# A change to a kernel

A Trainium2 kernel in Tile for eight cores. Each change is traced through the code before it is run; then its result is given, and at the end why.

## The inputs

From the reference program:

~~~python
kernel_name = 'mk_seq_preln_d1_jaxref_r4_bfd567'
~~~

The reference program's inputs, by name, type and shape, before any split over the cores:

~~~text
L0_attn_x: bfloat16 [2, 2048, 512]
L0_attn_CQ_w: bfloat16 [128, 512]
L0_attn_CQ_b: bfloat16 [128]
L0_attn_CQC_w: bfloat16 [0, 128]
L0_attn_CQC_b: bfloat16 [0]
L0_attn_CQR_w: bfloat16 [128, 512]
L0_attn_CQR_b: bfloat16 [128]
L0_attn_CKV_w: bfloat16 [128, 512]
L0_attn_CKV_b: bfloat16 [128]
L0_attn_CKR_w: bfloat16 [128, 512]
L0_attn_CKR_b: bfloat16 [128]
L0_attn_CKC_w: bfloat16 [0, 128]
L0_attn_CKC_b: bfloat16 [0]
L0_attn_CV_w: bfloat16 [128, 128]
L0_attn_CV_b: bfloat16 [128]
L0_attn_OUT_w: bfloat16 [512, 128]
L0_attn_OUT_b: bfloat16 [512]
L0_ffn_gate_w: bfloat16 [8, 512]
L0_ffn_w1: bfloat16 [8, 512, 352]
L0_ffn_w2: bfloat16 [8, 352, 512]
L0_ffn_w3: bfloat16 [8, 512, 352]
L0_ffn_sw1: bfloat16 [512, 352]
L0_ffn_sw2: bfloat16 [352, 512]
L0_ffn_sw3: bfloat16 [512, 352]
~~~

## The kernel

This version passes the check below. Parts that the changes do not touch are left out, as marked.

~~~python
import numpy as np
from contextlib import ExitStack
import concourse.bass as bass
from concourse import mybir
from concourse.masks import make_identity
F = mybir.dt.float32
B = mybir.dt.bfloat16
E = mybir.EngineType
A = mybir.ActivationFunctionType
ALU = mybir.AluOpType
AX = mybir.AxisListType
GROUP = [list(range(8))]
H = 352
HP = 384
CAP = 64
I32 = mybir.dt.int32
SHIFT = 296.0
BOUND2 = 350464.0
NORM2 = 900.0
FORCE = 0
def input_shard_spec():
    return {"L0_attn_x": ("core_a", ("core_b", "hbm"), None)}
def rope_tables():
    inv = 1.0 / 10000.0 ** (np.arange(0, 128, 2, dtype=np.float32) / np.float32(128))
    ang = np.arange(2048, dtype=np.float32)[None, :] * inv.astype(np.float32)[:, None]
    ang = np.concatenate([ang, ang], 0).astype(np.float64)
    sign = np.where(np.arange(128) < 64, -1.0, 1.0)[:, None]
    return np.stack([np.cos(ang), np.sin(ang) * sign], 1).astype(np.float32)
def kernel(tc, ins, outs):
# ... lines 30 to 36 left out
    SYNC = mybir.DependencyInfo(mybir.DependencyClass.Sync, mybir.DependencyReason.DATA)
    def after(later, earlier):
        tc.add_manual_dep(later.ins, earlier.ins.name, SYNC, reason="order")
    with ExitStack() as es:
        sb = es.enter_context(tc.sbuf_pool(name="sb", bufs=1))
        wk = es.enter_context(tc.sbuf_pool(name="wk", bufs=2))
        pS = es.enter_context(tc.psum_pool(name="pS", bufs=2))
        pA = es.enter_context(tc.psum_pool(name="pA", bufs=1))
        pH = es.enter_context(tc.psum_pool(name="pH", bufs=3))
        xs = sb.tile([128, 4, 512], B, name="xs")
        xv = g["x"][0].rearrange("(j p) d -> p j d", p=128)
        for j in (0, 2):
            nc.sync.dma_start(out=xs[:, j : j + 2, :], in_=xv[:, j : j + 2, :])
        wnat = sb.tile([128, 3, 512], B, name="wnat", tag="t_wnat")
        for i, n in enumerate(("CKR_w", "CQR_w", "CKV_w")):
            nc.sync.dma_start(out=wnat[:, i, :], in_=g[n][:, :])
        zer = sb.tile([128, 512], B, name="zer")
        nc.vector.memset(zer[:], 0.0)
        mhalf = sb.tile([128, 1], F, name="mhalf")
        nc.vector.memset(mhalf[:], -0.5)
        ones = sb.tile([1, 128], B, name="ones")
        nc.vector.memset(ones[:], 1.0)
        warm = sb.tile([128, 2], F, name="warm")
        nc.scalar.activation(warm[:, 0:1], mhalf[:], A.Gelu)
        ident = sb.tile([128, 128], B, name="ident")
        make_identity(nc, ident[:])
        cs = sb.tile([128, 2, 512], F, name="cs", tag="t_cs")
        nc.gpsimd.dma_start(out=cs[:], in_=tab[:, :].rearrange("p (t s) -> p t s", t=2)[:, :, bass.ds(sh0, 512)])
        rows = sb.tile([1, 1024], B, name="rows")
        for i, n in enumerate(("CKR_b", "CQR_b", "CKV_b", "CV_b")):
            nc.sync.dma_start(out=rows[:, 128 * i : 128 * i + 128], in_=g[n].rearrange("(o p) -> o p", o=1))
        cvn = sb.tile([128, 128], B, name="cvn")
        nc.sync.dma_start(out=cvn[:], in_=g["CV_w"][:, :])
        nc.sync.dma_start(out=rows[:, 512:1024], in_=g["OUT_b"].rearrange("(o p) -> o p", o=1))
        own = sb.tile([128, 4, 128], B, name="own")
        nc.sync.dma_start(out=own[:], in_=g["OUT_w"].rearrange("(k p) c -> p k c", p=128))
        gwn = sb.tile([8, 512], B, name="gwn")
        nc.sync.dma_start(out=gwn[:], in_=g["gate_w"][:, :])
        Va = sb.tile([128, 8, 4, 32], B, name="Va")
        QT = sb.tile([128, 8, 512], B, name="QT")
        KT = sb.tile([128, 8, 512], B, name="KT")
        nc.vector.memset(KT[:, 0:4], 0.0)
        nc.vector.memset(QT[:, 0:4], 0.0)
        def norm(src, dst):
            st = wk.tile([128, 6], F, name="st")
            mv = wk.tile([128, 2], F, name="mv")
            rs = wk.tile([128, 1], F, name="rs")
            nc.vector.bn_stats(st[:], src)
            nc.vector.bn_aggr(mv[:], st[:])
            nc.vector.tensor_scalar(rs[:], mv[:, 1:2], 1e-5, None, op0=ALU.add)
            p = nc.gpsimd.tensor_tensor(rs[:], rs[:], mhalf[:], op=ALU.pow)
            nc.vector.tensor_scalar(dst, src, mv[:, 0:1], rs[:], op0=ALU.subtract, op1=ALU.mult)
            return p
        def tr(n):
            return pH.tile([128, n, 128], B, name="tr", tag="h")
        dummy = pA.tile([128, 512], F, name="dummy", tag="acc")
        def keep_busy(n, rhs):
            for _ in range(n):
                nc.tensor.matmul(dummy[:], zer[:, 0:128], rhs, start=True, stop=True)
        keep_busy(10, zer[:])
        wT = sb.tile([128, 5, 4, 128], B, name="wT", tag="t_wT")
# ... lines 98 to 106 left out
        xnT = sb.tile([128, 4, 512], B, name="xnT", tag="t_xnT")
        for j in range(4):
            xn = wk.tile([128, 512], B, name="xn")
# ... lines 110 to 118 left out
        bp = pH.tile([128, 5], F, name="bp", tag="h")
# ... lines 120 to 124 left out
        bias = sb.tile([128, 5], F, name="bias")
        nc.scalar.copy(bias[:], bp[:])
        cvT = sb.tile([128, 128], B, name="cvT")
# ... lines 128 to 130 left out
        cvb = sb.tile([128, 128], F, name="cvb")
        t = pH.tile([128, 128], F, name="pcvb", tag="h")
        nc.tensor.matmul(t[:], ones[:], rows[:, 384:512], start=True, stop=True)
        nc.scalar.copy(cvb[:], t[:])
        def proj(pool, tag, i):
            p = pool.tile([128, 512], F, name="pp", tag=tag)
            for k in range(4):
                nc.tensor.matmul(p[:], wT[:, i, k], xnT[:, k], start=k == 0, stop=k == 3)
            return p
        hm = sb.tile([128, 8], B, name="hm")
# ... lines 141 to 143 left out
        qk = sb.tile([128, 2, 512], B, name="qk")
        gelus = []
        ckv = sb.tile([128, 512], B, name="ckv")
        for i in range(2):
            pp = proj(pS, "s", i)
            tt = wk.tile([128, 2, 512], F, name="tt", tag="big")
# ... lines 150 to 156 left out
        vs = sb.tile([128, 8, 4, 32], B, name="vs")
        nc.gpsimd.memset(vs[:, :, :, 16:32], 0.0)
        nc.gpsimd.memset(vs[:, :, :, 16:17], 1.0)
        pv = pH.tile([128, 4, 128], F, name="pv", tag="h")
# ... lines 161 to 165 left out
        sq = sb.tile([128, 2, 512], B, name="sq")
# ... lines 167 to 169 left out
        w1 = sb.tile([128, 9, 4, HP], B, name="w1")
        w3 = sb.tile([128, 9, 4, HP], B, name="w3")
        w2 = sb.tile([128, 9, 3, 512], B, name="w2")
# ... lines 173 to 188 left out
        tri = sb.tile([128, 128], B, name="tri")
        nc.gpsimd.memset(tri[:], 1.0)
        nc.gpsimd.affine_select(out=tri[:], in_=tri[:], pattern=[[1, 128]], compare_op=ALU.is_gt, fill=0.0, base=0, channel_multiplier=-1)
        causal = sb.tile([128, 128], B, name="causal")
        nc.gpsimd.tensor_tensor(causal[:], tri[:], ident[:], op=ALU.add)
        slot = sb.tile([128, 128], F, name="slot")
        nc.gpsimd.iota(slot[:], pattern=[[1, 128]], base=-128, channel_multiplier=0, allow_small_or_imprecise_dtypes=True)
        slotb = sb.tile([128, 128], B, name="slotb")
        nc.gpsimd.tensor_copy(slotb[:], slot[:])
        owT = sb.tile([128, 4, 128], B, name="owT")
        gT = sb.tile([128, 4, 8], B, name="gT")
        ob = sb.tile([128, 512], B, name="ob")
        identf = sb.tile([128, 128], F, name="identf")
# ... lines 202 to 204 left out
        ao = sb.tile([128, 4, 8, 16], B, name="ao")
        mx = sb.tile([128, 3], F, name="mx")
        fl = sb.tile([1, 8], F, name="fl")
        ints = sb.tile([1, 8], I32, name="ints")
        flg = sb.tile([128, 3], F, name="flg")
        allf = sb.tile([128, 8, 3], F, name="allf")
        CORE = [E.PE, E.Activation, E.DVE, E.Pool]
        tail_mask = sb.tile([128, 128], F, name="tail_mask")
        nc.gpsimd.memset(tail_mask[:], 0.0)
        nc.gpsimd.affine_select(out=tail_mask[:], in_=tail_mask[:], pattern=[[-1, 128]], compare_op=ALU.is_ge, fill=-3e38, base=0, channel_multiplier=1)
        def true_max():
            m = wk.tile([128, 32, 32], B, name="rowmax", tag="big")
            nc.vector.memset(m[:], 0.0)
            keep = wk.tile([128, 1], F, name="keep")
            nc.vector.memset(keep[:], 1.0)
            nc.gpsimd.affine_select(out=keep[:], in_=keep[:], pattern=[[0, 1]], compare_op=ALU.not_equal, fill=0.0, base=-16, channel_multiplier=1)
            nc.gpsimd.affine_select(out=keep[:], in_=keep[:], pattern=[[0, 1]], compare_op=ALU.not_equal, fill=0.0, base=-80, channel_multiplier=1)
            for b in range(2):
                for qt in range(16):
                    c = 16 * b + qt
                    nk = (qt + 1) * 128
                    part = wk.tile([128, 6], F, name="part")
                    q = Qv[64 * b : 64 * b + 16, qt // 4, qt % 4, :]
                    for n, k0 in enumerate(range(0, nk, 512)):
                        w = min(512, nk - k0)
                        p = pS.tile([128, 2, 512], F, name="s", tag="s")
                        nc.tensor.matmul(p[:, 0, 0:w], q, KT[64 * b : 64 * b + 16, k0 // 512, 0:w], start=True, stop=True)
                        if k0 + w == nk:
                            d = wk.tile([128, 128], F, name="diag")
                            nc.vector.tensor_tensor(d[:], p[:, 0, w - 128 : w], tail_mask[:], op=ALU.add)
                            nc.vector.tensor_reduce(part[:, 5:6], d[:], axis=AX.X, op=ALU.max)
                            w -= 128
                        if w:
                            nc.vector.tensor_reduce(part[:, n : n + 1], p[:, 0, 0:w], axis=AX.X, op=ALU.max)
                        else:
                            nc.vector.tensor_copy(part[:, n : n + 1], part[:, 5:6])
                    nn = -(-nk // 512)
                    nc.vector.tensor_copy(part[:, nn : nn + 1], part[:, 5:6])
                    nc.vector.tensor_reduce(m[:, c, 16:17], part[:, 0 : nn + 1], axis=AX.X, op=ALU.max, negate=True)
            for i in range(4):
                t = pH.tile([128, 4, 128], B, name="mT", tag="h")
                for b in range(2):
                    for q in range(4):
                        nc.tensor.transpose(t[64 * b : 64 * b + 32, q], m[:, 16 * b + 4 * i + q], ident[:])
                for r in (0, 64):
                    nc.vector.scalar_tensor_tensor(
                        QT[r : r + 32, i], QT[r : r + 32, i], keep[r : r + 32], t[r : r + 32].rearrange("p q f -> p (q f)"), op0=ALU.mult, op1=ALU.add)
        tasks = []
        class Task:
            def __init__(self, eng, cost, fn, deps=(), acq=(), rel=(), prio=0.0, mode="f"):
                self.eng, self.cost, self.fn, self.mode, self.prio = eng, cost, fn, mode, prio
                self.deps = [d for d in deps if d is not None]
                self.acq, self.rel, self.end, self.slots = acq, rel, None, {}
                tasks.append(self)
        T = Task
        def copier(cost, dst, src, deps, acq=(), rel=(), prio=0.0):
            t = T("AV", cost, None, deps, acq, rel, prio)
            t.fn = lambda: (nc.vector.tensor_copy if t.eng == "V" else nc.scalar.copy)(dst(), src())
            return t
        sizes = {"s": 2, "a": 1, "h": 3, "pt": 4, "xc": 2, "gs": 8, "gg": 4, "yb": 1, "sw": 2, "allr": 2}
        def emit_in_order():
            for t in tasks:
                if t.fn:
                    t.fn()
            tasks.clear()
        def emit_scheduled():
            rings = {k: [] for k in sizes}
            free = {"P": 0.0, "A": 0.0, "V": 0.0, "G": 0.0}
            mode = "f"
            left = list(enumerate(tasks))
            while left:
                cands = []
                for n, t in left:
                    if any(d.end is None for d in t.deps):
                        continue
                    start = 0.0
                    ok = True
                    for k in t.acq:
                        ring = rings[k]
                        if len(ring) >= sizes[k]:
                            r = ring[len(ring) - sizes[k]]
                            if r[0] is None:
                                ok = False
                                break
                            start = max(start, r[0] + 0.2)
                    if not ok:
                        continue
                    for e in ("A", "V") if t.eng == "AV" else (t.eng,):
                        at = start
                        for d in t.deps:
                            at = max(at, d.end + (0.0 if d.eng is None else 0.06 if d.eng == e == "P" else 0.13 if d.eng == e else 0.2 if d.eng == "P" else 0.17))
                        if e:
                            at = max(at, free[e])
                        cands.append((at, n, t, e))
                assert cands, [(t.eng, t.acq) for _, t in left[:20]]
                first = min(c[0] for c in cands)
                near = [c for c in cands if c[0] <= first + 0.02]
                start, n, t, e = min(near, key=lambda c: (c[2].prio, c[1]))
                if t.eng == "AV":
                    both = [c for c in cands if c[2] is t]
                    start, e = min((c[0] + t.cost[c[3] == "V"], c[3]) for c in both)
                    t.eng, t.cost = e, t.cost[e == "V"]
                    start -= t.cost
                cost = t.cost
                if t.eng == "P" and t.mode != mode:
                    cost += 0.1
                    mode = t.mode
                t.end = start + cost
                if t.eng:
                    free[t.eng] = t.end
                for k in t.acq:
                    slot = [None]
                    rings[k].append(slot)
                    t.slots[k] = slot
                for owner, k in t.rel:
                    owner.slots[k][0] = t.end
                if t.fn:
                    t.fn()
                left.remove((n, t))
            tasks.clear()
        start_of, here, su = {}, {}, []
        oTs = [wk.tile([128, 2, 128], B, name="oT", bufs=4) for _ in range(4)]
        def attention(j):
            fill = bool(here)
            pr = 10 * j + 5
            d = {}
            lo = lambda kt: max(0, -(-(kt - j) // 4))
            groups, kt = [], 0
            while kt < 13 + j:
                n = {4: 1, 3: 1, 2: 2, 1: 4}[4 - lo(kt)]
                groups.append(list(range(kt, min(kt + n, 13 + j))))
                kt += n
            def unit(g, kts):
                i0 = lo(kts[0])
                na = 4 - i0
                n = len(kts)
                def S():
                    st = d["s", g] = pS.tile([128, 2, 512], F, name="s", tag="s")
                    sv = st[:, :, 0 : n * na * 128].rearrange("p b (n f) -> p b n f", n=n)
                    if fill and j < 1:
                        w = 256 if j == 0 else 256
                        for b in range(2):
                            nc.tensor.matmul(st[:, b, 0:w], zer[64 * b : 64 * b + 64, 0:128], zer[64 * b : 64 * b + 64, 0:w], start=True, stop=True)
                    for q, kt in enumerate(kts):
                        for b in range(2):
                            nc.tensor.matmul(
                                sv[:, b, q], Kv[64 * b : 64 * b + 64, kt // 4, kt % 4, :], Qv[64 * b : 64 * b + 64, i0:4, j, :], start=True, stop=True)
                def X():
                    pt = d["p", g] = wk.tile([128, 2, n, na, 128], B, name="pt", bufs=4)
                    nc.scalar.activation(pt[:].rearrange("p b n a f -> p b (n a f)"), d["s", g][:, :, 0 : n * na * 128], A.Exp, scale=0.25)
                def M(q):
                    pt = d["p", g]
                    if fill:
                        nc.vector.tensor_tensor(pt[:, :, q, 0], pt[:, :, q, 0], causal[:, None, :].to_broadcast([128, 2, 128]), op=ALU.mult)
                        return
                    nc.gpsimd.affine_select(
                        out=pt[:, :, q, 0], in_=pt[:, :, q, 0], pattern=[[0, 2], [1, 128]], compare_op=ALU.is_ge, fill=0.0, base=0, channel_multiplier=-1)
                def V():
                    if g == 0:
                        d["a"] = pA.tile([128, 2, 128], F, name="acc", tag="acc")
# ... lines 365 to 388 left out
        Ar = sb.tile([128, 4, 8, 16], B, name="Ar")
        x1 = sb.tile([128, 4, 512], F, name="x1")
        xh = sb.tile([128, 4, 512], B, name="xh", tag="t_cs")
        xhT = sb.tile([128, 4, 4, 128], B, name="xhT", tag="t_wT")
        sel = sb.tile([128, 4, 8, CAP], B, name="sel", tag="t_xnT")
        swT = sb.tile([128, 4, 4, 128], B, name="swT", tag="t_wnat")
        res = sb.tile([128, 4, 512], B, name="res")
        allr = sb.tile([128, 2, 8, 512], B, name="allr")
        tps = sb.tile([128, 4, 8, 1], B, name="tps")
        cbs = sb.tile([128, 4, 8, 1], B, name="cbs")
        ov = sb.tile([128, 4, 8], F, name="ov")
        base = sb.tile([128, 5, 8], F, name="base")
        nc.gpsimd.memset(base[:, 0], 0.0)
        hot = sb.tile([128, 8], F, name="hot")
        hs_ = sb.tile([128, 4], F, name="hs_")
        flh = sb.tile([1, 8], F, name="flh")
        names = sb.tile([1, 8], F, name="names")
        nc.gpsimd.iota(names[:], pattern=[[1, 8]], base=0, channel_multiplier=0, allow_small_or_imprecise_dtypes=True)
        onesq = sb.tile([128, 128], B, name="onesq")
        nc.gpsimd.memset(onesq[:], 1.0)
        def setup(dep):
            d = {}
            def P1():
                d["o"] = pH.tile([128, 4, 128], B, name="tr", tag="h")
                for k in range(4):
                    nc.tensor.transpose(d["o"][:, k], own[:, k], ident[:])
            def P2():
                d["g"] = pH.tile([128, 4, 8], B, name="tg", tag="h")
                for k in range(4):
                    nc.tensor.transpose(d["g"][:, k], gwn[:, k * 128 : (k + 1) * 128], ident[0:8, 0:8])
            def P3():
                d["b"] = pH.tile([128, 512], F, name="pob", tag="h")
                nc.tensor.matmul(d["b"][:], ones[:], rows[:, 512:1024], start=True, stop=True)
# ... lines 422 to 426 left out
        def norms(dep):
            d = {}
            def P():
                nb = d["nb"] = pH.tile([128, 2, 8, 4], F, name="nb", tag="h")
                for i in range(2):
                    for j in range(4):
                        nc.tensor.matmul(nb[:, i, :, j], sq[:, i, j * 128 : j * 128 + 128], hm[:], start=True, stop=True)
            a = T("G", 2.2, lambda: nc.gpsimd.tensor_tensor(sq[:], qk[:], qk[:], op=ALU.mult), [dep], prio=90)
            p = T("P", 0.25, P, [a], ["h"], prio=90)
            return T("V", 0.25, lambda: nc.vector.tensor_reduce(flg[:, 0:2], d["nb"][:].rearrange("p i s j -> p i (s j)"), axis=AX.X, op=ALU.max), [p], rel=[(p, "h")], prio=90)
        def verdict(dep):
            d = {}
            def P():
                d["t"] = pH.tile([1, 3, 128], F, name="mt", tag="h")
                for i in range(3):
                    nc.tensor.transpose(d["t"][:, i], mx[:, i : i + 1], identf[:])
            def V1():
                nc.vector.tensor_reduce(fl[:, 0:3], d["t"][:], axis=AX.X, op=ALU.max)
            def V2():
                nc.vector.tensor_tensor(fl[:, 3:4], fl[:, 0:1], fl[:, 1:2], op=ALU.mult)
                nc.vector.tensor_scalar(fl[:, 4:6], fl[:, 0:2], NORM2, None, op0=ALU.is_gt)
            def V3():
                nc.vector.scalar_tensor_tensor(fl[:, 3:4], fl[:, 3:4], BOUND2, fl[:, 2:3], op0=ALU.is_gt, op1=ALU.max)
            def V4():
                nc.vector.tensor_reduce(fl[:, 0:1], fl[:, 3:6], axis=AX.X, op=ALU.max)
            t = T("V", 0.2, lambda: nc.vector.tensor_reduce(mx[:], allf[:].rearrange("p r f -> p f r"), axis=AX.X, op=ALU.max), [dep], prio=230)
# ... lines 453 to 457 left out
        def post(j, at_done, base_done=None, fresh=True):
            pr = 10 * j + 6
            d = {}
            def P1():
                d["o"] = pH.tile([128, 2, 2, 2, 32], B, name="ot", tag="h")
                for i in range(2):
                    nc.tensor.transpose(d["o"][:, i].rearrange("p b r c -> p (b r c)"), oTs[j][:, i], ident[:])
            def V1():
                o = d["o"]
                rd = wk.tile([128, 2, 2, 2, 1], F, name="rd")
                nc.vector.reciprocal(rd[:], o[:, :, :, :, 16:17])
                for b in range(2):
                    nc.vector.tensor_tensor(
                        ao[:, j, 4 * b : 4 * b + 4].rearrange("p (h r) c -> p h r c", h=2), o[:, :, b, :, 0:16],
                        rd[:, :, b].to_broadcast([128, 2, 2, 16]), op=ALU.mult)
            def G1():
                with tc.collective(replica_groups=GROUP, shared_outs=[Ar[:, j]], sems=1) as cc:
                    n = cc.remote_dma_broadcast_einops(Ar[:, j], ao[:, j], remote_sem=cc.sems[0], rearrange="R P S F -> S P R F")
                    cc.wait_inc(cc.sems[0], n, acquire=[Ar[:, j]])
            def P2():
                d["t"] = pH.tile([128, 1, 128], B, name="tr", tag="h")
                nc.tensor.transpose(d["t"][:, 0], Ar[:, j].rearrange("p r c -> p (r c)"), ident[:])
            def V2():
                d["at"] = wk.tile([128, 128], B, name="at")
                i = nc.vector.tensor_copy(d["at"][:], d["t"][:, 0])
                if fresh:
                    load_weights(i, *{0: (5, 6), 1: (7,)}.get(j, ()))
            def P3():
                d["p"] = pH.tile([128, 512], F, name="o", tag="h")
                nc.tensor.matmul(d["p"][:], d["at"][:], owT[:].rearrange("p k c -> p (k c)"), start=True, stop=True)
            def V3():
                nc.vector.tensor_add(x1[:, j], d["p"][:], x1[:, j])
                st = wk.tile([128, 6], F, name="st")
                mv = d["mv"] = wk.tile([128, 2], F, name="mv")
                rs = d["rs"] = wk.tile([128, 1], F, name="rs")
                nc.vector.bn_stats(st[:], x1[:, j])
                nc.vector.bn_aggr(mv[:], st[:])
                nc.vector.tensor_scalar(rs[:], mv[:, 1:2], 1e-5, None, op0=ALU.add)
            def G3():
                nc.gpsimd.tensor_tensor(d["rs"][:], d["rs"][:], mhalf[:], op=ALU.pow)
            def V4():
                nc.vector.tensor_scalar(xh[:, j], x1[:, j], d["mv"][:, 0:1], d["rs"][:], op0=ALU.subtract, op1=ALU.mult)
            def P4():
                d["t4"] = pH.tile([128, 4, 128], B, name="tr", tag="h")
                for k in range(4):
                    nc.tensor.transpose(d["t4"][:, k], xh[:, j, k * 128 : (k + 1) * 128], ident[:])
            def P5():
                d["lg"] = pH.tile([128, 8], F, name="lg", tag="h")
                for k in range(4):
                    nc.tensor.matmul(d["lg"][:], xhT[:, j, k], gT[:, k], start=k == 0, stop=k == 3)
            def A5():
                d["sg"] = wk.tile([128, 8], F, name="sg")
                nc.scalar.activation(d["sg"][:], d["lg"][:], A.Tanh, scale=0.5)
            def V5():
                l = wk.tile([128, 8], F, name="l")
                m8 = wk.tile([128, 8], F, name="m8")
                d["ms"] = wk.tile([128, 8], B, name="ms")
                nc.vector.tensor_copy(l[:], d["lg"][:])
                nc.vector.max(m8[:], l[:])
                nc.vector.tensor_scalar(d["ms"][:], l[:], m8[:, 1:2], None, op0=ALU.is_ge)
            def P6():
                d["ps"] = pH.tile([128, 2, 8], F, name="ps", tag="h")
                nc.tensor.matmul(d["ps"][:, 0], tri[:], d["ms"][:], start=True, stop=True)
                nc.tensor.matmul(d["ps"][:, 1], onesq[:], d["ms"][:], start=True, stop=True)
            def V6():
                tp = tps[:, j]
                nc.vector.scalar_tensor_tensor(tp[:, :, 0], d["ms"][:], -128.0, d["ps"][:, 0], op0=ALU.mult, op1=ALU.add)
                nc.vector.tensor_scalar(ov[:, j], d["ps"][:, 1], -float(CAP), 0.0, op0=ALU.add, op1=ALU.max)
                nc.vector.tensor_tensor(
                    sel[:, j], slotb[:, None, 0:CAP].to_broadcast([128, 8, CAP]), tp.to_broadcast([128, 8, CAP]), op=ALU.is_equal)
            def V7():
                sg = d["sg"]
                dn = wk.tile([128, 1], F, name="dn")
                nc.vector.scalar_tensor_tensor(sg[:], sg[:], 1.0, d["ms"][:], op0=ALU.add, op1=ALU.mult)
                nc.vector.tensor_reduce(dn[:], sg[:], axis=AX.X, op=ALU.add)
                nc.vector.tensor_scalar(dn[:], dn[:], 2e-20, 0.8, op0=ALU.add, op1=ALU.mult)
                nc.vector.reciprocal(dn[:], dn[:])
                nc.vector.tensor_scalar(cbs[:, j, :, 0], sg[:], dn[:], None, op0=ALU.mult)
            def G7():
                d["sw"] = wk.tile([128, 8, CAP], B, name="sw")
                nc.gpsimd.tensor_tensor(d["sw"][:], sel[:, j], cbs[:, j].to_broadcast([128, 8, CAP]), op=ALU.mult)
                nc.gpsimd.tensor_tensor(base[:, j + 1], base[:, j], ov[:, j], op=ALU.add)
            p1 = T("P", 0.13, P1, [at_done], ["h"], prio=pr)
# ... lines 541 to 550 left out
            p4 = T("P", 0.22, P4, [v4], ["h"], prio=pr)
            v4b = copier((0.48, 0.33), lambda: xhT[:, j], lambda: d["t4"][:], [p4], rel=[(p4, "h")], prio=pr)
            p5 = T("P", 0.1, P5, [v4b], ["h"], prio=pr)
            a5 = T("A", 0.06, A5, [p5], prio=pr)
            v5 = T("V", 0.54, V5, [p5, a5], rel=[(p5, "h")], prio=pr)
            p6 = T("P", 0.06, P6, [v5], ["h"], prio=pr)
            v6 = T("V", 0.81, V6, [p6], rel=[(p6, "h")], prio=pr)
            v7 = T("V", 0.94, V7, [v6, a5], prio=pr)
            g7 = T("G", 1.15, G7, [v7], ["sw"], prio=pr + 60)
            d.update(xhT=v4b, sel=v6, swd=g7, v7=v7)
            return d
        def routed(j, d, selv, y_extra, out, pr, wready=None, spare=False, deps=(), before=()):
            pool, tag, hk = (pS, "s", "s") if spare else (pH, "h", "h")
            r = {}
            def xc():
                if "xc" not in r:
                    r["xc"] = allr[:, 0, 0:4].rearrange("p k (e s) -> p k e s", e=8) if spare else wk.tile([128, 4, 8, CAP], B, name="xc", tag="big")
                return r["xc"]
            def ybt():
                if "yb" not in r:
                    r["yb"] = allr[:, 0, 4:8] if spare else wk.tile([128, 4, 512], B, name="yb", bufs=1)
                return r["yb"]
            sT = allr[:, 1, 0].rearrange("p (c t) -> p c t", c=4) if spare else swT[:, j]
            first = None
            gots = []
            def gather(k):
                def P():
                    r["gp", k] = pool.tile([128, 8, CAP], F, name="gp", tag=tag)
                    nc.tensor.matmul(r["gp", k][:].rearrange("p e s -> p (e s)"), xh[:, j, k * 128 : (k + 1) * 128], selv().rearrange("p e s -> p (e s)"), start=True, stop=True)
                p = T("P", 0.27, P, [d["sel"]] + list(deps), [hk] + (["xc"] if k == 0 else []), prio=pr)
                c = copier((0.48, 0.6), lambda: xc()[:, k], lambda: r["gp", k][:], [p], rel=[(p, hk)], prio=pr)
                return p, c
            for k in range(4):
                p, c = gather(k)
                first = first or p
                gots.append(c)
            def hidden(e):
                def P():
                    hu = r["hu", e] = pool.tile([128, 2, 3, CAP], F, name="hs", tag=tag)
                    for v, w in enumerate((w1, w3)):
                        for ht in range(3):
                            for k in range(4):
                                nc.tensor.matmul(hu[:, v, ht], w[:, e, k, ht * 128 : ht * 128 + 128], xc()[:, k, e], start=k == 0, stop=k == 3)
                def A1():
                    r["th", e] = allr[:, 1, 1, 0 : 3 * CAP].rearrange("p (t s) -> p t s", t=3) if spare else wk.tile([128, 3, CAP], B, name="ths")
                    nc.scalar.activation(r["th", e][:], r["hu", e][:, 0], A.Tanh, scale=0.5)
                def V1():
                    hu = r["hu", e]
                    gg = r["g", e] = allr[:, 1, 2 + e % 4, 0 : 3 * CAP].rearrange("p (t s) -> p t s", t=3) if spare else wk.tile([128, 3, CAP], B, name="gs", bufs=8)
                    nc.vector.scalar_tensor_tensor(gg[:], r["th", e][:], 1.0, hu[:, 0], op0=ALU.add, op1=ALU.mult)
                    nc.vector.tensor_tensor(gg[:], gg[:], hu[:, 1], op=ALU.mult)
                p = T("P", 0.8, P, gots + ([wready[e]] if wready and wready.get(e) else []), [hk] if spare else [hk, "gs"], prio=pr)
                a = T("A", 0.21, A1, [p], prio=pr)
                return p, T("V", 0.67, V1, [a], rel=[(p, hk)], prio=pr)
            parts = 2 if j == 3 and not spare else 1
            outs_ = [[] for _ in range(parts)]
            for c in range(4):
                pair = [hidden(2 * c), hidden(2 * c + 1)]
                if c == 1:
                    def PT():
                        r["t"] = pool.tile([128, 4, 128], B, name="tr", tag=tag)
                        for k in range(4):
                            nc.tensor.transpose(r["t"][:, k], d["sw"][:, 2 * k : 2 * k + 2].rearrange("p e s -> p (e s)"), ident[:])
                    pt_ = T("P", 0.26, PT, [d["swd"]], [hk], prio=pr)
                    ct = copier((0.48, 0.33), lambda: sT, lambda: r["t"][:], [pt_], rel=[(pt_, hk)] + ([(d["swd"], "sw")] if d["swd"].slots is not None and "sw" in d["swd"].acq else []), prio=pr)
                def down(lo, w, c=c, pair=pair):
                    def P():
                        ys = r["ys", c, lo] = pool.tile([128, w], F, name="ys", tag=tag)
                        for ht in range(3):
                            sz = 96 if ht == 2 else 128
                            for q in range(2):
                                nc.tensor.matmul(ys[64 * q : 64 * q + 64], r["g", 2 * c + q][0:sz, ht], w2[0:sz, 2 * c + q, ht, lo : lo + w], start=ht == 0, stop=ht == 2)
                    p = T("P", 0.8 * w / 512, P, [pair[0][1], pair[1][1]], [hk] + (["yb"] if c == 0 and lo == 0 and not spare else []),
                          rel=[] if spare or lo + w < 512 else [(pair[0][0], "gs"), (pair[1][0], "gs")], prio=pr + (lo > 0), mode="c")
                    return p, copier((0.27 + 0.21 * (w // 512), 0.33 + 0.27 * (w // 512)), lambda: ybt()[:, c, lo : lo + w], lambda: r["ys", c, lo][:], [p], rel=[(p, hk)], prio=pr)
# ... lines 626 to 630 left out
            def PY(lo, w):
                y = r["y", lo] = pool.tile([128, w], F, name="y", tag=tag)
                ex = y_extra()
                for n, (gg, q, ht) in enumerate(ex):
                    sz = 96 if ht == 2 else 128
                    nc.tensor.matmul(y[:], gg[0:sz, q], w2[0:sz, 8, ht, lo : lo + w], start=n == 0, stop=False)
                for c in range(4):
                    nc.tensor.matmul(y[:], sT[:, c], ybt()[:, c, lo : lo + w], start=c == 0 and not ex, stop=c == 3)
            extra_rel = d.get("gg_rel", []) if not spare else []
            ends, last = [], None
            for n in range(parts):
                w = 512 // parts
                py = last = T("P", 0.27 * (4 if spare else 7) / parts, (lambda lo=n * w: PY(lo, w)), outs_[n] + [ct, last] + (d.get("shared", []) if not spare else []) + list(before), [hk],
                              rel=([] if spare else [(firsty, "yb"), (first, "xc")]) + extra_rel if n == parts - 1 else [], prio=pr)
                ends.append(T("V", 0.62 / parts + (0.05 if parts > 1 else 0), (lambda lo=n * w: out(r["y", lo], lo, w)), [py], rel=[(py, hk)], prio=pr))
            return ends
        def moe(j, d, final, wready=None, before=()):
# ... lines 648 to 650 left out
            def half(hts):
                m = len(hts)
                r = {}
                def P():
                    hu = r["hu"] = pH.tile([128, 2, 2, 128], F, name="hu", tag="h")
                    for q, ht in enumerate(hts):
                        for v, w in enumerate((w1, w3)):
                            for k in range(4):
                                nc.tensor.matmul(hu[:, v, q], w[:, 8, k, ht * 128 : ht * 128 + 128], xhT[:, j, k], start=k == 0, stop=k == 3)
                def A1():
                    r["th"] = wk.tile([128, 2, 128], B, name="th")
                    nc.scalar.activation(r["th"][:, 0:m], r["hu"][:, 0, 0:m], A.Tanh, scale=0.5)
                def V1():
                    hu, th = r["hu"], r["th"]
                    gg = wk.tile([128, 2, 128], B, name="gg", bufs=4)
                    nc.vector.scalar_tensor_tensor(gg[:, 0:m], th[:, 0:m], 1.0, hu[:, 0, 0:m], op0=ALU.add, op1=ALU.mult)
                    nc.vector.scalar_tensor_tensor(gg[:, 0:m], gg[:, 0:m], 0.5, hu[:, 1, 0:m], op0=ALU.mult, op1=ALU.mult)
                    for q, ht in enumerate(hts):
                        sh.append((gg, q, ht))
                p = T("P", 0.55 * m, P, [d["xhT"]], ["h", "gg"], prio=pr)
                a = T("A", 0.06 + 0.1 * m, A1, [p], prio=pr)
                v = T("V", 0.27 + 0.265 * m, V1, [a], rel=[(p, "h")], prio=pr)
                d["shared"].append(v)
                d["gg_rel"].append((p, "gg"))
            half((0, 1))
            half((2,))
            return routed(j, d, lambda: sel[:, j], lambda: sh, lambda y, lo, w: final(j, y, lo, w), pr, wready, before=before)
        def spill(pd, norms_done):
            pr = 112
            r = {}
            g7 = pd[3]["swd"]
            u = wk.tile([128, 2, 4, 8], F, name="u8")
            v = wk.tile([128, 2, 4, 1], F, name="v8")
            hb = hot[:, None, :].to_broadcast([128, 4, 8])
            def V1():
                nc.vector.tensor_reduce(hs_[:, 0:1], base[:, 4], axis=AX.X, op=ALU.max)
                nc.vector.tensor_reduce(hs_[:, 1:2], base[:, 4], axis=AX.X, op=ALU.add)
            def V2():
                nc.vector.tensor_scalar(hot[:], base[:, 4], hs_[:, 0:1], None, op0=ALU.is_ge)
                nc.vector.tensor_scalar(hs_[:, 2:3], hs_[:, 1:2], hs_[:, 0:1], None, op0=ALU.is_gt)
                nc.vector.scalar_tensor_tensor(u[:, 0], tps[:, :, :, 0], -float(CAP), base[:, 0:4], op0=ALU.is_ge, op1=ALU.mult)
            def V4():
                nc.vector.scalar_tensor_tensor(hs_[:, 3:4], hs_[:, 0:1], 0.0, flg[:, 2:3], op0=ALU.is_gt, op1=ALU.is_gt)
            def G4():
                nc.gpsimd.tensor_tensor(hot[:], hot[:], hs_[:, 3:4].to_broadcast([128, 8]), op=ALU.mult)
                nc.gpsimd.tensor_tensor(flh[:], hot[0:1], names[:], op=ALU.mult)
                nc.gpsimd.tensor_tensor(u[:, 0], u[:, 0], tps[:, :, :, 0], op=ALU.add)
                nc.gpsimd.tensor_tensor(u[:, 0], u[:, 0], hb, op=ALU.mult)
                nc.gpsimd.tensor_tensor(u[:, 1], cbs[:, :, :, 0], hb, op=ALU.mult)
            def V5():
                nc.vector.tensor_reduce(hs_[0:1, 3:4], flh[:], axis=AX.X, op=ALU.add)
                nc.vector.tensor_reduce(v[:, :, :, 0], u[:], axis=AX.X, op=ALU.add)
                nc.vector.tensor_copy(ints[:, 2:3], hs_[0:1, 3:4])
                s2 = r["s2"] = wk.tile([128, 2, 4, CAP], B, name="s2", tag="pt", bufs=4)
                nc.vector.tensor_tensor(
                    s2[:, 0], slotb[:, None, 128 - CAP : 128].to_broadcast([128, 4, CAP]), v[:, 0].to_broadcast([128, 4, CAP]), op=ALU.is_equal)
            def G5():
                s2 = r["s2"]
                nc.gpsimd.tensor_tensor(s2[:, 1], s2[:, 0], v[:, 1].to_broadcast([128, 4, CAP]), op=ALU.mult)
                with tc.collective(replica_groups=GROUP, shared_outs=[allf[:]], sems=1) as cc:
                    n = cc.remote_dma_broadcast_einops(allf[:], flg[:], remote_sem=cc.sems[0], repeat="R p f -> S p R f")
                    cc.wait_inc(cc.sems[0], n, acquire=[allf[:]])
            def P6():
                r["e"] = nc.values_load(ints[0:1, 2:3], engines=[E.PE], min_val=0, max_val=7)
                gp = r["gp"] = pS.tile([128, 4, CAP], F, name="gp2", tag="s")
                for k in range(4):
                    for j in range(4):
                        nc.tensor.matmul(gp[:, k], xh[:, j, k * 128 : (k + 1) * 128], r["s2"][:, 0, j], start=j == 0, stop=j == 3)
            def V6():
                r["x2"] = wk.tile([128, 4, CAP], B, name="x2", tag="pt", bufs=4)
                nc.vector.tensor_copy(r["x2"][:], r["gp"][:])
            def P7():
                r["t2"] = pS.tile([CAP, 4, 128], B, name="t2", tag="s")
                for j in range(4):
                    nc.tensor.transpose(r["t2"][:, j], r["s2"][:, 1, j], ident[:])
            def A7():
                r["sT"] = wk.tile([CAP, 4, 128], B, name="sT", tag="pt", bufs=4)
                nc.scalar.copy(r["sT"][:], r["t2"][:])
            def P8(q):
                if q == 0:
                    r["hu"] = pS.tile([128, 2, 512], F, name="hu2", tag="s")
                for k in range(4):
                    nc.tensor.matmul(r["hu"][0:CAP, q, 0:H], r["x2"][:, k], (w1, w3)[q][:, bass.ds(r["e"], 1), k, 0:H].rearrange("p o h -> p (o h)"), start=k == 0, stop=k == 3)
            def A8():
                r["g2"] = wk.tile([CAP, 2, 512], B, name="g2", tag="pt", bufs=4)
                nc.scalar.activation(r["g2"][:, 1, 0:H], r["hu"][0:CAP, 0, 0:H], A.Tanh, scale=0.5)
            def V8():
                g2, hu = r["g2"], r["hu"]
                nc.vector.scalar_tensor_tensor(g2[:, 0, 0:H], g2[:, 1, 0:H], 1.0, hu[0:CAP, 0, 0:H], op0=ALU.add, op1=ALU.mult)
                nc.vector.tensor_tensor(g2[:, 0, 0:H], g2[:, 0, 0:H], hu[0:CAP, 1, 0:H], op=ALU.mult)
            def P9():
                r["t3"] = pS.tile([128, 3, CAP], B, name="t3", tag="s")
                for ht in range(3):
                    sz = 96 if ht == 2 else 128
                    nc.tensor.transpose(r["t3"][0:sz, ht], r["g2"][:, 0, ht * 128 : ht * 128 + sz], ident[0:CAP, 0:CAP])
            def A9():
                r["gT2"] = wk.tile([128, 3, CAP], B, name="gT2", tag="pt", bufs=4)
                nc.scalar.copy(r["gT2"][:, 0:2], r["t3"][:, 0:2])
                nc.scalar.copy(r["gT2"][0:96, 2], r["t3"][0:96, 2])
            def P10():
                r["y2"] = pS.tile([128, 512], F, name="y2", tag="s")
                for ht in range(3):
                    sz = 96 if ht == 2 else 128
                    nc.tensor.matmul(r["y2"][0:CAP], r["gT2"][0:sz, ht], w2[0:sz, bass.ds(r["e"], 1), ht].rearrange("p o d -> p (o d)"), start=ht == 0, stop=ht == 2)
            def A10():
                r["yb"] = wk.tile([CAP, 512], B, name="yb2", tag="pt", bufs=4)
                nc.scalar.copy(r["yb"][:], r["y2"][0:CAP])
            def P11(j):
                r["o", j] = pS.tile([128, 512], F, name="y3", tag="s")
                nc.tensor.matmul(r["o", j][:], r["sT"][:, j], r["yb"][:], start=True, stop=True)
            v1 = T("V", 0.15, V1, [g7], prio=pr)
            v2 = T("V", 0.45, V2, [v1], prio=pr)
            v3 = T("V", 0.1, lambda: nc.vector.scalar_tensor_tensor(flg[:, 2:3], hs_[:, 0:1], float(CAP), hs_[:, 2:3], op0=ALU.is_gt, op1=ALU.max), [v2], prio=pr)
# ... lines 764 to 787 left out
        def final(j, y, lo=0, w=512):
            adds[j] = adds.get(j, 0) + w
            nc.vector.tensor_add((res if adds[j] > 512 else x1)[:, j, lo : lo + w], y[:], x1[:, j, lo : lo + w])
        def send(j, store, parts=1):
            w = 512 // parts
            dst = [allr[:, j % 2, :, n * w : n * w + w] for n in range(parts)]
            with tc.collective(replica_groups=GROUP, shared_outs=dst, sems=parts) as cc:
                inc = [
                    cc.remote_dma_broadcast_einops(dst[n], res[:, j, n * w : n * w + w], remote_sem=cc.sems[n], repeat="R p f -> S p R f")
                    for n in range(parts)]
                for n in range(parts):
                    cc.wait_inc(cc.sems[n], inc[n], acquire=[dst[n]])
            for n in range(parts):
                store.dma_start(
                    out=out.rearrange("b (i j p) d -> j p (b i) d", j=4, p=128)[j, :, :, n * w : n * w + w], in_=dst[n])
        def base_row(j):
            nc.vector.tensor_tensor(x1[:, j], xs[:, j], ob[:], op=ALU.add)
        keep_busy(6, zer[:])
        with tc.manual_schedule(engines={E.PE, E.Activation, E.DVE, E.Pool, E.SP}):
# ... lines 807 to 817 left out
            def spread(x, i):
                def fn():
                    a, b = (KT[64:80, i], KT[0:16, 4 + i]) if x == "K" else (Qv[64:80, 0:4, i, :], Qv[0:16, 4:8, i, :])
                    c = nc.vector.tensor_copy(a, b)
                    if (x, i) == ("Q", 0):
                        load_weights(c, 2, 3, 4)
                here[x, i] = T("V", 0.25, fn, [arr[x]], prio=-1 if i == 0 else 1 + i)
# ... lines 825 to 828 left out
            for j in range(4):
# ... lines 830 to 833 left out
                if j == 0:
                    su[:] = setup(start_of["first"])
                b = T("V", 0.6, (lambda j=j: base_row(j)), [su[0]], prio=80 + j)
                pd[j] = post(j, done, b)
                wready.update({e: pd[j]["w"] for e in {0: (5, 6), 1: (7,)}.get(j, ())})
            for j in range(4):
                if j == 3:
# ... lines 841 to 845 left out
            for j in range(4):
                gs_ = T("G", 0.8, (lambda j=j: send(j, nc.sync, len(fin[j]))), fin[j] + [sp[j], prev, start_of["att"]], prio=200)
                prev = T(None, 3.2, None, [gs_])
            emit_scheduled()
            rare = nc.values_load(ints[0:1, 0:1], engines=CORE + [E.SP], min_val=0, max_val=1)
            with tc.If(rare > (0 if not FORCE else -1)):
                true_max()
                adds.clear()
                su.clear()
                for j in range(4):
                    base_row(j)
                    d = post(j, attention(j), fresh=False)
                    moe(j, d, final)
                    emit_in_order()
                    s2 = wk.tile([128, 8, CAP], B, name="sel2", tag="pt", bufs=4)
                    sw2 = wk.tile([128, 8, CAP], B, name="sw2", tag="pt", bufs=4)
# ... lines 862 to 864 left out
                    z = T(None, 0.0, None)
                    routed(j, {"sel": z, "swd": z, "sw": sw2}, lambda: s2[:], lambda: [], lambda y, lo, w: final(j, y, lo, w), 0, spare=True)
                    emit_in_order()
                    send(j, nc.scalar)
~~~

## The check

Each version is built for the chip and then run in the instruction-level simulator with its race detector on. The run must end, and the outputs must be finite and agree with the reference within bounds. A version can fail by a data race, a semaphore race, a deadlock, NaN or inf, wrong values, a read of memory that it has not written, or a refusal by the build. The simulator fills memory that was never written with NaN and refuses most reads of bytes that still belong to an earlier tile. Tile gives a tile its slot at its first write; tiles of one tag take their slots in the order in which the code first writes them, while other ready work may be reordered; a deadlock over slots is found when the kernel is built.

## Change 1, to the kernel above

~~~diff
--- before.py
+++ after.py
@@ -1,3 +1,4 @@
+import re
 import numpy as np
 from contextlib import ExitStack
 import concourse.bass as bass
@@ -17,7 +18,26 @@
 SHIFT = 296.0
 BOUND2 = 350464.0
 NORM2 = 900.0
-FORCE = 0
+ORDER = """
+3 4 11 12 15 13 5 50 7 16 46 18 14 V47 V51 21 17 19 24 20 9 22 25 6 8 28 43 23 26 31 29 161 105 35 32 27 36
+30 73 33 34 37 76 38 V39 74 44 80 77 81 53 83 78 54 75 84 79 86 55 82 52 89 87 93 85 90 88 96 91 94 45 48 V49
+97 100 98 220 92 101 95 57 126 127 99 129 130 102 103 58 60 V104 132 106 136 133 61 128 131 134 137 107 139
+140 142 135 138 62 145 108 141 63 143 146 10 144 64 V65 149 152 66 241 150 156 147 67 68 110 153 69 148 242
+154 157 151 111 182 243 155 113 158 70 159 183 114 185 A160 115 244 162 186 245 188 189 191 163 192 249 184
+246 187 164 116 190 195 117 251 198 196 199 V250 247 193 V118 119 V252 201 194 V248 120 121 197 71 202 204
+208 166 205 209 122 167 200 123 203 169 211 215 170 212 72 216 269 206 213 291 253 207 217 210 214 292 A270
+218 171 172 A254 293 A219 173 A174 221 124 175 258 222 176 255 259 177 256 223 178 260 257 263 264 179 125
+266 261 265 267 268 225 A262 226 228 229 271 273 230 274 276 275 A272 277 281 231 282 278 232 A233 279 283
+234 284 235 V280 236 301 285 A302 319 286 V320 237 294 238 287 295 296 297 239 A288 299 289 V300 A298 180 240
+303 391 290 341 A304 323 392 305 342 393 394 324 343 325 306 308 395 313 309 314 307 310 315 316 311 317 326
+318 334 A312 327 335 396 331 328 336 397 332 321 333 329 337 V322 A330 349 351 399 V338 400 353 A350 428 A352
+347 A354 401 A429 339 A348 355 356 340 363 366 181 364 357 423 403 365 367 424 368 344 345 480 402 425 358
+346 359 373 405 404 374 360 361 375 371 406 369 V372 A362 A370 407 376 377 408 426 378 381 382 409 384 V427
+385 383 386 420 410 412 421 422 481 387 482 379 430 V388 414 413 A380 V431 415 432 389 V433 487 390 450 437
+434 438 V451 444 489 483 439 435 447 445 436 448 446 449 456 459 457 466 460 458 461 469 467 468 416 470 471
+417 418 491 454 462 442 484 A455 V443 472 A463 419 452 A473 440 485 A453 464 486 474 A441 V465 476 V475 477
+478 479 493
+"""
 def input_shard_spec():
     return {"L0_attn_x": ("core_a", ("core_b", "hbm"), None)}
 def rope_tables():
@@ -261,66 +281,17 @@
             t = T("AV", cost, None, deps, acq, rel, prio)
             t.fn = lambda: (nc.vector.tensor_copy if t.eng == "V" else nc.scalar.copy)(dst(), src())
             return t
-        sizes = {"s": 2, "a": 1, "h": 3, "pt": 4, "xc": 2, "gs": 8, "gg": 4, "yb": 1, "sw": 2, "allr": 2}
         def emit_in_order():
             for t in tasks:
                 if t.fn:
                     t.fn()
             tasks.clear()
         def emit_scheduled():
-            rings = {k: [] for k in sizes}
-            free = {"P": 0.0, "A": 0.0, "V": 0.0, "G": 0.0}
-            mode = "f"
-            left = list(enumerate(tasks))
-            while left:
-                cands = []
-                for n, t in left:
-                    if any(d.end is None for d in t.deps):
-                        continue
-                    start = 0.0
-                    ok = True
-                    for k in t.acq:
-                        ring = rings[k]
-                        if len(ring) >= sizes[k]:
-                            r = ring[len(ring) - sizes[k]]
-                            if r[0] is None:
-                                ok = False
-                                break
-                            start = max(start, r[0] + 0.2)
-                    if not ok:
-                        continue
-                    for e in ("A", "V") if t.eng == "AV" else (t.eng,):
-                        at = start
-                        for d in t.deps:
-                            at = max(at, d.end + (0.0 if d.eng is None else 0.06 if d.eng == e == "P" else 0.13 if d.eng == e else 0.2 if d.eng == "P" else 0.17))
-                        if e:
-                            at = max(at, free[e])
-                        cands.append((at, n, t, e))
-                assert cands, [(t.eng, t.acq) for _, t in left[:20]]
-                first = min(c[0] for c in cands)
-                near = [c for c in cands if c[0] <= first + 0.02]
-                start, n, t, e = min(near, key=lambda c: (c[2].prio, c[1]))
-                if t.eng == "AV":
-                    both = [c for c in cands if c[2] is t]
-                    start, e = min((c[0] + t.cost[c[3] == "V"], c[3]) for c in both)
-                    t.eng, t.cost = e, t.cost[e == "V"]
-                    start -= t.cost
-                cost = t.cost
-                if t.eng == "P" and t.mode != mode:
-                    cost += 0.1
-                    mode = t.mode
-                t.end = start + cost
-                if t.eng:
-                    free[t.eng] = t.end
-                for k in t.acq:
-                    slot = [None]
-                    rings[k].append(slot)
-                    t.slots[k] = slot
-                for owner, k in t.rel:
-                    owner.slots[k][0] = t.end
+            for e, n in re.findall(r"([AV]?)(\d+)", ORDER):
+                t = tasks[int(n)]
+                t.eng = e or t.eng
                 if t.fn:
                     t.fn()
-                left.remove((n, t))
             tasks.clear()
         start_of, here, su = {}, {}, []
         oTs = [wk.tile([128, 2, 128], B, name="oT", bufs=4) for _ in range(4)]
@@ -848,7 +819,7 @@
                 prev = T(None, 3.2, None, [gs_])
             emit_scheduled()
             rare = nc.values_load(ints[0:1, 0:1], engines=CORE + [E.SP], min_val=0, max_val=1)
-            with tc.If(rare > (0 if not FORCE else -1)):
+            with tc.If(rare > 0):
                 true_max()
                 adds.clear()
                 su.clear()
~~~

### Trace

1. Hunks in order.
- `import re` is added.
- `FORCE = 0` goes and the string `ORDER` arrives: task numbers, some with A or V in front.
- `sizes` and the list scheduler inside `emit_scheduled` go. The new loop takes `tasks[int(n)]`, sets `t.eng = e or t.eng` and calls `t.fn()`. Tags affected by order include s (2), acc (1), h (3), pt (4), big (2), gs (8), gg (4), yb (1), sw (2), plus every fixed buffer that tasks share.
- `tc.If(rare > (0 if not FORCE else -1))` becomes `rare > 0`.

2. The `If` hunk: with FORCE = 0 the old expression is `rare > 0`. Same value. No other use of FORCE or `sizes` is printed.

3. What holds the order now? Formerly `deps`, `acq` and `rel` gated each emission. Now only the text of ORDER does, inside `tc.manual_schedule(engines={E.PE, E.Activation, E.DVE, E.Pool, E.SP})`. Semaphores follow the program order of accesses, so a consumer emitted before its producer gets no wait on that producer. The numbering must therefore be rebuilt.

4. Numbering from the printed constructors.
- Attention 0 has 8 groups of S, X, V plus 4 masks = 28 tasks: 11 to 38, then copier V39.
- Attention 1 is 73 to 103, V104. Attention 2 is 126 to 159, A160. Attention 3 is 182 to 218, A219.
- Each `post` ends p4, v4b, p5, a5, v5, p6, v6, v7, g7. The letters on V65, V118, A174, A233 sit exactly on v4b. Hence v7/g7 are 71/72, 124/125, 180/181, 239/240.
- `moe` 0, 1, 2 take 50 tasks each: 241-290, 291-340, 341-390. Spill starts at 391, `moe` 3 is 420-479, verdict starts at 480, sends are 487, 489, 491, 493.
Parts of attention, post, routed, moe, setup, spill and verdict are left out, but counts and letters agree with this.

5. Is a task lost? Absent numbers: 0-2, 40-42, 56, 59, 109, 112, 165, 168, 224, 227, 398, 411, 488, 490, 492 and the last delay 494. The pattern 56/59, 109/112, 165/168, 224/227 is two per `post`, after G1 and around the weight load; 488, 490, 492 are `prev = T(None, 3.2, None, [gs_])`. These fit tasks without a function. No number with a visible function is missing.

6. Tag s and pt, first trips: S11, X12, S15, X16, S18, S21. S18 reuses S11's slot after X12; S21 reuses S15's after X16. Middle: S139 follows X133, S142 follows X137. Last: S211 follows X205, S215 follows X209. For pt (4): X25 follows V14, X140 follows V128, X212 follows V200, X216 follows V203. The spill runs 399, 400, 401, 403, 402, 405, 404, 406, 407: `hu2` at 403 takes `gp2`'s slot after V6 at 400, and `t3` at 407 takes `t2`'s after A7 at 402. No cycle.

7. Tag acc, one slot: the first V of attention 1 is 75, after V39; 128 is after V104; 184 is after A160. Closed.

8. Tag h, three slots. The visible allocations begin 50, 46, 44, 53, 48, 57, 60, 106, 64, 66, 241, 110, 69, 113. For 57, its third predecessor 44 is released by 45, which stands earlier; for 113, its third predecessor 241 is released by 243, two places before it. Middle: 339 needs 353 released by A354, earlier; 355 needs 428 released by A429, earlier. End: 476 needs 440 released by A441, and 478 needs 464 released by V465. Every allocation checked this way has its third predecessor released, so no slot deadlock appears.

9. Out-of-order gathers: 249 stands before 247, so k = 1 precedes k = 0. Does the xc tile exist? `if "xc" not in r` creates it at whichever copier runs first, V250. Likewise `ybt` is made at A455 in `moe` 3. PY 476 follows A441, A453, A463, A473, its four lower halves; 478 follows V443, A455, V465, V475. In `moe` 3 half (2,) at 423 precedes half (0,1) at 420; `sh` is only a list summed by PY, and both V1 tasks (425, 422) precede 476.

10. Tag sw, two slots: 72, 125, then 240, which needs 72's tile read by PT 269: earlier. 181 needs 125's tile read by 319: earlier. The slots are satisfied, yet this shows g7 of j = 3 before g7 of j = 2. The text reads `A298 180 240 303 391 290` and, later, `363 366 181 364`.

11. Does anything in G7 couple the trips? Besides `sw`, it runs `nc.gpsimd.tensor_tensor(base[:, j + 1], base[:, j], ov[:, j], op=ALU.add)`. With ORDER:
- 72: base[:,1] = base[:,0] + ov[:,0]; base[:,0] is memset to 0.
- 125: base[:,2] = base[:,1] + ov[:,1].
- 240: base[:,4] = base[:,3] + ov[:,3].
- 181: base[:,3] = base[:,2] + ov[:,2].
So 240 reads base[:,3] before its only printed writer. The printed deps of g7 are only `[v7]`, so a legal order by `deps` and slots can still break this chain.

12. Could the numbers be off by one, making 181 something else? 182 must be the first S of attention 3, since 37 tasks up to 218 then end at copier A219; and `return d` follows g7 directly in `post`, so 181 is the last task of post(2). Also 391, the spill's V1, depends on `g7 = pd[3]["swd"]` and follows 240 at once. The identification stands.

13. Could a dependency rescue it? 240 and 181 are both on GpSimd, emitted in that order under a manual schedule. The later write can only be made to wait for the earlier read. `base` is `sb.tile([128, 5, 8], F, name="base")`, its own tag, and the only other printed write is `nc.gpsimd.memset(base[:, 0], 0.0)`. Column 3 holds nothing when 240 runs.

14. Consequence: V1 at 391 reduces base[:,4], and 392 reads `base[:, 0:4]`, column 3 still unwritten since 181 comes much later. The simulator's fill is NaN there. The unwritten read itself is certain on every run.

15. Remaining: sends 487, 489, 491, 493 stay in order, and verdict 480-486 stays in order. The rare branch uses `emit_in_order`, where copiers with eng "AV" still take `nc.scalar.copy`, and G7 runs j = 0 to 3 in order. Nothing further.

16. Weighing: slots and tag order close; one order that the task list does not express is broken. The forecast is that task 240 reads base[:,3] before 181 writes it, a read of never-written memory; NaN on the way is the neighbouring way for it to show.

Verdict before the run: it reads memory that it has not written, or goes out of bounds (chance of passing: 7 in 100).

### Result

The version read memory that it had not written, or went out of bounds.

~~~text
concourse.bass_interp.WorkerFailure: Worker process crashed during simulation: 1 (exit code 1), 2 (exit code 1), 3 (exit code 1), 4 (exit code 1), 5 (exit code 1), 6 (exit code 1), 7 (exit code 1), 8 (exit code 1)
Worker 1 raised RuntimeError: Attempt to read data for sbuf tensor base_395 (id: 82) accessed memory that's uninitialized
(The other workers' errors are in this exception's `raised`, and on stderr.)
~~~

## Trying a fix

Steps 11 to 14 found this fault. The sbuf tensor `base_395` is the tile `base`; the uninitialized part is `base[:, 3]`, read by task 240 before 181. A repair must put 181 after 180 and ahead of 240, because 391 needs 240's result.

~~~diff
--- before.py
+++ after.py
@@ -29,8 +29,8 @@
 218 171 172 A254 293 A219 173 A174 221 124 175 258 222 176 255 259 177 256 223 178 260 257 263 264 179 125
 266 261 265 267 268 225 A262 226 228 229 271 273 230 274 276 275 A272 277 281 231 282 278 232 A233 279 283
-234 284 235 V280 236 301 285 A302 319 286 V320 237 294 238 287 295 296 297 239 A288 299 289 V300 A298 180 240
+234 284 235 V280 236 301 285 A302 319 286 V320 237 294 238 287 295 296 297 239 A288 299 289 V300 A298 180 181 240
 303 391 290 341 A304 323 392 305 342 393 394 324 343 325 306 308 395 313 309 314 307 310 315 316 311 317 326
 318 334 A312 327 335 396 331 328 336 397 332 321 333 329 337 V322 A330 349 351 399 V338 400 353 A350 428 A352
-347 A354 401 A429 339 A348 355 356 340 363 366 181 364 357 423 403 365 367 424 368 344 345 480 402 425 358
+347 A354 401 A429 339 A348 355 356 340 363 366 364 357 423 403 365 367 424 368 344 345 480 402 425 358
 346 359 373 405 404 374 360 361 375 371 406 369 V372 A362 A370 407 376 377 408 426 378 381 382 409 384 V427
 385 383 386 420 410 412 421 422 481 387 482 379 430 V388 414 413 A380 V431 415 432 389 V433 487 390 450 437
~~~

The chain through `base` now runs 72, 125, 181, 240, and V7 at 180 stands just before 181. Of the two `sw` slots, 181 takes 72's, read by 269, and 240 takes 125's, read by 319; both readers stand earlier. Task 369 still follows 181, and the set of numbers is unchanged. What remains is another coupling outside `deps` that this crash hid, in spill or in left-out lines; the printed ones close, so passing is likely. Chance of passing: 88 in 100.

The patched version passed the check.

The run confirms that task 181 ahead of 240 cures the uninitialized read and that the new place of 181 causes no failure in the check; the patched version was not run on a chip. It gives up only the late place of one task in ORDER. It does not mend the task list: `g7` still declares only `[v7]`, so an ORDER made anew from that list could break the chain again.

## Why change 1 failed

The rule comes from the code and the message: a read is ordered only behind writes emitted earlier, so a frozen order must itself place each writer first. Before the change no printed edge kept the four g7 tasks in order either, only the start times and `prio` of the list scheduler; parts of the task list are left out. A chip would be harmed: stale SBUF bytes enter `base[:, 4]`, which decides `hot` and the spill (not run).

The trace in hindsight. The forecast was right, and steps 10, 11 and 13 decided it. Step 4 says "v7/g7 are 71/72, 124/125, 180/181, 239/240"; that holds for the failing ORDER. Step 12 is slightly wrong where it says that 391 follows 240 at once: 303 stands between them in `240 303 391`. The identification of 240 does not depend on this. Steps 4 and 5 rebuilt the numbering from partly left-out `attention`, `post`, `routed`, `moe` and `spill`; the letters supported it, and the pass of the patched version, which moves only 181, bears it out for g7. The slot checks in steps 6 to 10 were sampled; the runs show that the build found no slot deadlock in either version.

To carry over. When a scheduler that honours dependencies is replaced by a frozen task order, list every buffer that passes a value between tasks without a declared edge, such as a running sum carried from trip to trip, and check that each writer stands ahead of its readers, because an undeclared chain is kept by nothing else.
